# A change to a kernel

A Trainium2 kernel in raw Bass. Each change is traced through the code before it is run; then its result is given, and at the end why.

## The inputs

From the reference program:

~~~python
kernel_name = 'mk_audio_tower_d1_tok_audfeat256_r4_4c1b69'
~~~

The reference program's inputs, by name, type and shape:

~~~text
x: float32 [8, 4, 375]
L0_tok_W1: float32 [64, 4]
L0_tok_b1: float32 [64]
L0_tok_W2: float32 [64, 64]
L0_tok_b2: float32 [64]
L0_tok_W3: float32 [64, 4]
L0_tok_b3: float32 [64]
L0_tok_W4: float32 [64, 64]
L0_tok_b4: float32 [64]
L0_attn_edge_index: int32 [2, 16384]
L0_attn_edge_attr: float32 [16384, 3]
L0_attn_Wq: float32 [64, 64]
L0_attn_bq: float32 [64]
L0_attn_Wk: float32 [64, 64]
L0_attn_bk: float32 [64]
L0_attn_Wv: float32 [64, 64]
L0_attn_bv: float32 [64]
L0_attn_Wo: float32 [64, 64]
L0_attn_bo: float32 [64]
L0_attn_We: float32 [3, 8]
L0_attn_be: float32 [8]
L0_ffn_W_gat: float32 [64, 16]
L0_ffn_att_src: float32 [4, 4]
L0_ffn_att_dst: float32 [4, 4]
L0_ffn_b_gat: float32 [16]
L0_ffn_ln_gamma: float32 [16]
L0_ffn_ln_beta: float32 [16]
L0_ffn_W1: float32 [4, 64, 128]
L0_ffn_b1: float32 [4, 128]
L0_ffn_W2: float32 [4, 128, 64]
L0_ffn_b2: float32 [4, 64]
L0_ffn_edge_index: int32 [2, 262144]
~~~

## The kernel

This version passes the check below. Parts that the changes do not touch are left out, as marked.

~~~python
from contextlib import ExitStack
import numpy as np
import concourse.bass as bass
from concourse import mybir
F32 = mybir.dt.float32
F16 = mybir.dt.float16
BF16 = mybir.dt.bfloat16
I32 = mybir.dt.int32
ALU = mybir.AluOpType
ACT = mybir.ActivationFunctionType
AX = mybir.AxisListType.X
MAX_ALL = bass.bass_isa.ReduceOp.max
B, DIN, L, D = 8, 4, 375, 64
STEPS = 8
H, HD = 8, 8
M = B * L
P = 125
KT = L // P
NT = M // P
GH, EX = 4, 4
GF = GH * EX
HID = 2 * D
E_ATT = 16384
JA = E_ATT // 128
E_GAT = 262144
JG = E_GAT // 128
LAST = M - 1
EPS = 1e-5
NEG = -1e30
MAGIC = 12582912.0
CAP = 104
OWN_PARTS, OWN_KEEP = 4, 40
RANKS = 8
SLOTS = 128 * RANKS
SRC_BITS, TILE_BITS = 12, 5
SKIP = float(P * SLOTS + 72000)
SPLIT, LONG = 80, 96
GROUP = 64
PART, KEEP = 128, 48
NPART = JG // PART
KEPT = NPART * KEEP
HOTS = KEPT // 16
ATTR_AT = 8
FEW = 72
NO_SLOT = float(L * 128)
RES = 2 * GH + GF
Q_PART = (0, 0, 1, 0, 2, 1)
K_PART = (0, 1, 0, 2, 0, 1)
BIAS_ROW = 8 * len(Q_PART)
MAX_ROW = BIAS_ROW + 3
MAX_PARTS = 2
ONES_ROW = 3 * H
def constants():
# ... lines 54 to 63 left out
        for part in range(3):
# ... lines 65 to 71 left out
    fold = np.ascontiguousarray(np.tile(np.eye(32, dtype=np.float32), (4, 1))[:, :NT])
# ... lines 73 to 84 left out
def graph_transformer_block(nc, x, w_step, w_in, w_mix, w_c,
# ... lines 86 to 90 left out
    with ctx:
        def sb(name, shape, dt=F32):
            return ctx.enter_context(nc.sbuf_tensor(name, shape, dt))
        def sem(name):
            return ctx.enter_context(nc.semaphore(name))
        exchange = nc.dram_tensor("exchange", (P * SLOTS, 1), F32, kind="Internal").ap()
        node_rows = nc.dram_tensor("node_rows", (M, GF + GH), F32, kind="Internal").ap()
        beyond_few = nc.dram_tensor("beyond_few", (128, 1), F32, kind="Internal").ap()
        last_edges = nc.dram_tensor("last_edges", (L * 128, 1), F32, kind="Internal").ap()
        edge_rows = nc.dram_tensor("edge_rows", (P * CAP, RES), F32, kind="Internal").ap()
        ps = ctx.enter_context(nc.psum_tensor("ps", [128, 8, 512], F32))
        wstep = sb("wstep", [128, 128])
        win = sb("win", [6, 128])
        wmix = sb("wmix", [128, D])
        wc = sb("wc", [7, D])
# ... lines 106 to 124 left out
        part = sb("part", [128, 1])
# ... lines 126 to 130 left out
        big = sb("big", [128, 8, JG])
        def view(first, at, shape, dt=F32):
            n = int(np.prod(shape))
            flat = big[:, first:8, :].rearrange("p a b -> p (a b)")
            flat = flat[:, at:at + n] if dt is F32 else flat[:, at:at + n // 2].bitcast(dt)
            names = "abcd"[:len(shape)]
            if len(shape) == 1:
                return flat
            return flat.rearrange(f"p ({' '.join(names)}) -> p {' '.join(names)}", **dict(zip(names[1:], shape[1:])))
        h = sb("h", [128, NT, D])
        xn = sb("xn", [128, NT, D])
        sq = sb("sq", [128, NT, D])
# ... lines 143 to 193 left out
        member = sb("member", [128, CAP, NT])
        at_least = tok_x[:, :, :].rearrange("p a b -> p (a b)")[:, 0:NT * CAP].rearrange("p (t c) -> p t c", t=NT)
        spare = member[:, :, :].rearrange("p a b -> p (a b)")
        tgt_key, tgt_list, tgt_val, tgt_slot, tgt_new = (spare[:, k * JA:(k + 1) * JA] for k in range(5))
        tgt_no, tgt_j, tgt_slot_i = (spare[:, k * JA:(k + 1) * JA].bitcast(I32) for k in range(5, 8))
        endf = sb("endf", [128, 2, NT])
        end_idx = sb("end_idx", [128, NT], I32)
        has_real = sb("has_real", [128, NT])
        flags = sb("flags", [128, 5])
        clamped = sb("clamped", [128, NT])
        clampT = sb("clampT", [128, 128])
        got = state[:, :, :].rearrange("p a b -> p (a b)")[:, 0:CAP * (GF + GH)].rearrange(
            "p (c f) -> p c f", f=GF + GH)
# ... lines 207 to 216 left out
        ends = sb("ends", [128, NT, RES])
# ... lines 218 to 226 left out
        gnum = sb("gnum", [128, NT, GF])
        gsq = sb("gsq", [128, NT, GF])
        own_row = sb("own_row", [128, 1])
        gate = sb("gate", [128, NT, EX])
        hid = tok_x[:, 0:EX, :]
        yexp = view(0, 0, [NT, EX, D])
        wide = view(3, 0, [CAP * NT])
        res = view(5, 0, [CAP, RES])
# ... lines 235 to 243 left out
        vec = sem("vec")
# ... lines 245 to 270 left out
        centred = sem("centred")
        squared = sem("squared")
# ... lines 273 to 276 left out
        xn_ready = sem("xn_ready")
# ... lines 278 to 306 left out
        lists_ready = sem("lists_ready")
        hid_full = sem("hid_full")
        hid_ready = sem("hid_ready")
        y_full = sem("y_full")
        y_copied = sem("y_copied")
        exp_in = sem("exp_in")
        exp_out = sem("exp_out")
        res_ready = sem("res_ready")
        res_out = sem("res_out")
        ends_in = sem("ends_in")
        out_ready = sem("out_ready")
        out_done = sem("out_done")
        flags_ready = sem("flags_ready")
        flags_done = sem("flags_done")
        over_own = sem("over_own")
        over_ready = sem("over_ready")
# ... lines 323 to 327 left out
        g_ends_gathered = sem("g_ends_gathered")
# ... lines 329 to 338 left out
        class Own:
            def __init__(self, eng, own):
                self.eng, self.own, self.n = eng, own, 0
            def did(self, ins):
                ins.then_inc(self.own, 1)
                self.n += 1
            def settle(self):
                self.eng.wait_ge(self.own, self.n)
        def take(eng, s, n):
            eng.wait_ge(s, n)
            eng.sem_clear(s)
        def if_lists_overflowed(eng, body):
            eng.wait_ge(over_ready, 1)
            over = eng.value_load(over_i[0:1, 0:1], min_val=0, max_val=1)
            with eng.If(over > 0):
                with eng.Fori(0, E_GAT // GROUP) as i:
                    body(i)
        EARLY = 6
        N_CONSTS = 7
        N_WEIGHTS = 10
        HALF_U = ((0, 2), (64, 0))
        FIRST = [("qk", 0, 0), ("q0", 0, 0), ("k0", 0, 0), ("q1", 0, 0), ("k1", 0, 0), ("score", 0, 0), ("q2", 0, 0),
                 ("score", 1, 0), ("k2", 0, 0), ("score", 2, 0), ("q3", 0, 0), ("score", 3, 0), ("k3", 0, 0),
                 ("score", 4, 0), ("qk", 0, 1), ("score", 5, 0), ("v", 0, 0), ("score", 6, 0),
                 ("score", 7, 0), ("q0", 0, 1), ("k0", 0, 1), ("max0", 0, 0), ("q1", 0, 1), ("k1", 0, 1),
                 ("q2", 0, 1), ("k2", 0, 1), ("q3", 0, 1), ("k3", 0, 1)]
        ASIDE = [[("qk", 2), ("max1", 0)], [("norm1", -1), ("q0", 2)], [("k0", 2), ("onT", -1)], [("q1", 2), ("v", 1)],
                 [("k1", 2), ("out", -1)], [("q2", 2), ("norm0", 0)], [("k2", 2), ("max0", 1)], [("q3", 2), ("k3", 2)]]
        NOT_SHARED = ("score", "exp", "pv", "hist", "owner6", "owner7")
# ... lines 368 to 388 left out
        def shared(seq):
            return sum(kind not in NOT_SHARED for kind, _, _ in seq)
        N_FIRST, N_ZERO, N_TURN = shared(FIRST), shared(order(2, "hist", 0)), shared(order(2, "hist"))
        N_SIX = N_FIRST + N_ZERO + (B - 3) * N_TURN
        N_SEVEN = N_SIX + shared(order(1, "owner6"))
        N_SHARED = N_SEVEN + shared(order(0, "owner7"))
        def first_free_of(n):
            return (misc_free if n % 2 else first_free), n // 2 + 1
        def turns(eng, body):
            body(0, 0, N_FIRST, 2, "hist", 0)
            with eng.Fori(0, B // 2 - 2) as i:
                for par in (1, 0):
                    b = 2 * i + (2 - par)
                    body(b, par, (b - 1) * N_TURN + (N_FIRST + N_ZERO), 2, "hist")
            body(B - 3, 1, N_SIX - N_TURN, 2, "hist")
            body(B - 2, 0, N_SIX, 1, "owner6")
            body(B - 1, 1, N_SEVEN, 0, "owner7")
        @block.sync
        def _(sp):
            sp.dma_start(tgt_i[:, :], att_tgt).then_inc(tgt_in, 16)
            sp.dma_start(iota[:, :], c_iota).then_inc(tgt_in, 16)
            sp.dma_start(part[:, :], c_part).then_inc(tgt_in, 16)
            sp.dma_start(dst_i, gat_dst).then_inc(edges_in, 16)
            sp.dma_start(src_i, gat_src).then_inc(edges_in, 16)
            sp.wait_ge(zeros_set, 2)
            sp.dma_start(last_edges.rearrange("(p l) a -> p (l a)", p=P), own_tab[0:P, 0:KT * 128]).then_inc(last_zeroed, 16)
            sp.dma_start(exchange.rearrange("(p s) a -> p (s a)", p=P), own_tab[0:P, :]).then_inc(exchange_zeroed, 16)
            for a, b_ in ((wmix[:, :], w_mix), (wc[:, :], w_c)):
                sp.dma_start(a, b_).then_inc(mix_in, 16)
            for a, b_ in ((sel[:, :, :, :, :], c_sel), (ext[:, :, :], c_ext), (q_ones[:, :], c_q_ones), (fold[:, :], c_fold),
                          (eyeb[:, :], c_eyeb), (qk_scale[:, :], c_scale), (hot[:, :, :], c_hot)):
                sp.dma_start(a, b_).then_inc(consts_in, 16)
            for a, b_ in ((wqk[:, :], w_qk), (wv[:, :], w_v), (wo[:, :], w_o), (wgat[:, :], w_gat),
                          (w1s[:, :, :], w1), (w2s[:, :, :], w2), (b2s[:, :, :], b2.to_broadcast([128, EX, D])),
                          (lower[:, :], c_lower),
                          (we[:, :, :], w_e.rearrange("(o k) h -> o k h", o=1).to_broadcast([128, 4, H])),
                          (vecs[:, :, :], att_vec.rearrange("(o k) h -> o k h", o=1).to_broadcast([128, 5, GF]))):
                sp.dma_start(a, b_).then_inc(weights_in, 16)
            sp.wait_ge(tgt_listed, 1)
            sp.dma_start(beyond_few, tgt_list[:, FEW:FEW + 1]).then_inc(more_out, 16)
            sp.wait_ge(more_out, 16)
            sp.dma_start(more_row[0:1, :], beyond_few.rearrange("l a -> a l")).then_inc(more_in, 16)
            sp.wait_ge(last_written, 1)
            sp.dma_start(last[0:P, :, :], last_edges.rearrange("(k p l) a -> p k (l a)", k=KT, p=P)).then_inc(last_in, 16)
            with sp.Fori(0, B // 2) as i:
                for par in range(2):
                    for g, done in enumerate((max0_in, max1_in)):
                        sp.wait_ge(maxT_ready, 4 * i + 2 * par + g + 1)
                        for r in range(2):
                            for w in range(2):
                                to, at = 64 * w + MAX_ROW, (2 * w + r) * MAX_PARTS
                                sp.dma_start(qst[to:to + MAX_PARTS, par, 2 * g + r, :], maxT[at:at + MAX_PARTS, g, :]).then_inc(done, 16)
            sp.wait_ge(tab_ready, 1)
            sp.dma_start(node_rows.rearrange("(t p) f -> p t f", p=P), tab[0:P, :, :]).then_inc(tab_out, 16)
            sp.wait_ge(tab_out, 16)
            sp.dma_start(lastrow[:, :], node_rows[LAST:LAST + 1, :].to_broadcast([128, GF + GH])).then_inc(lastrow_in, 16)
            for n, c in enumerate((slice(0, SPLIT), slice(SPLIT, CAP))):
                sp.wait_ge(res_ready, n + 1)
                sp.dma_start(edge_rows.rearrange("(p c) f -> p c f", p=P)[:, c, :], res[0:P, c, :]).then_inc(res_out, 16)
            def group_in(i):
                take(sp, g_next, 1)
                for k, a in enumerate((gat_src, gat_dst)):
                    flat = a.rearrange("(o p) j -> o (p j)", o=1)
                    sp.dma_start(raw_i[:, k, :], flat[:, bass.ds(i * GROUP, GROUP)].to_broadcast([128, GROUP])).then_inc(g_raw_in, 16)
                take(sp, g_res, 1)
                sp.dma_start(edge_rows.rearrange("(p c) f -> p c f", p=P), res[0:P, :, :]).then_inc(g_res_out, 16)
            if_lists_overflowed(sp, group_in)
            sp.wait_ge(out_ready, 1)
            sp.dma_start(out.rearrange("b (k p) d -> p (b k) d", p=P), h[0:P, :, :]).then_inc(out_done, 16)
            sp.wait_ge(out_done, 16)
        @block.gpsimd
        def _(pool):
            pool.memset(xaug[:, :, :], 1.0).then_inc(zeros_set, 1)
            pool.wait_ge(zeros_set, 1)
            pool.memset(own_tab[:, :], 0.0).then_inc(zeros_set, 1)
            def write_last(first, end, done):
                for c in range(first, end):
                    pool.indirect_dma_start(
                        out=last_edges, out_offset=bass.IndirectOffsetOnAxis(ap=tgt_slot_i[:, c:c + 1], axis=0),
                        in_=tgt_val[:, c:c + 1], in_offset=None,
                        bounds_check=L * 128 - 1, oob_is_err=False).then_inc(done, 16)
            pool.wait_ge(tgt_slots_ready, 1)
            pool.wait_ge(last_zeroed, 16)
# ... lines 472 to 479 left out
            def gather_attributes():
                pool.wait_ge(last_ready, 1)
                for k in range(KT):
                    pool.indirect_dma_start(
                        out=attr[0:P, k, :], out_offset=None, in_=att_attr,
                        in_offset=bass.IndirectOffsetOnAxis(ap=last_i[0:P, k:k + 1], axis=0)).then_inc(attr_in, 16)
            pool.wait_ge(slots_ready, 1)
            pool.wait_ge(exchange_zeroed, 16)
# ... lines 488 to 495 left out
            pool.dma_start(own_tab[0:P, :], exchange.rearrange("(p s) a -> p (s a)", p=P)).then_inc(table_in, 16)
            def gather_rows(first, end, done):
                for c in range(first, end):
                    pool.indirect_dma_start(
                        out=got[0:P, c, :], out_offset=None, in_=node_rows,
                        in_offset=bass.IndirectOffsetOnAxis(ap=src_idx[0:P, c:c + 1], axis=0)).then_inc(done, 16)
            def gather_ends(done):
                for t in range(NT):
                    pool.indirect_dma_start(
                        out=ends[0:P, t, :], out_offset=None, in_=edge_rows,
                        in_offset=bass.IndirectOffsetOnAxis(ap=end_idx[0:P, t:t + 1], axis=0)).then_inc(done, 16)
            pool.wait_ge(lists_ready, 1)
            pool.wait_ge(tab_out, 16)
            gather_rows(0, SPLIT, gathered)
            gather_rows(SPLIT, LONG, gathered_late)
            pool.wait_ge(over_ready, 1)
            long_ = pool.value_load(over_i[0:1, 1:2], min_val=0, max_val=1)
            with pool.If(long_ > 0):
                gather_rows(LONG, CAP, long_in)
                pool.wait_ge(long_in, 16 * (CAP - LONG))
            pool.sem_inc(long_gathered, 1)
            pool.wait_ge(res_out, 32)
            gather_ends(ends_in)
            def landed(done, n, tell):
                pool.wait_ge(done, 16 * n)
                pool.dma_reset(range(done.num, done.num + 1))
                pool.sem_clear(done)
                pool.sem_inc(tell, 1)
            def group_rows(i):
                take(pool, g_lists, 1)
                gather_rows(0, GROUP, g_gathered)
                landed(g_gathered, GROUP, g_rows_in)
                take(pool, g_res_out, 16)
                gather_ends(g_ends_gathered)
                landed(g_ends_gathered, NT, g_ends_in)
            if_lists_overflowed(pool, group_rows)
        @block.tensor
        def _(pe):
            pe.wait_ge(tok_in, 64)
            for b in range(B):
# ... lines 536 to 552 left out
            def turn_xn(n):
                pe.wait_ge(xn_ready, n)
                for b in range(B):
                    for k in range(KT):
                        mm = pe.matmul(ps[0:D, b, k * P:(k + 1) * P], xn[0:P, b * KT + k, :], eye[0:P, 0:P],
                                       start=True, stop=True)
                    mm.then_inc(xT_done, 1)
# ... lines 560 to 617 left out
            def scores(c, par, k):
                base, pair = 64 * (k % 2), k // 2
                for t in range(KT):
                    mm = pe.matmul(ps[0:P, t, 0:L], qst[base:base + 64, par, pair, t * P:(t + 1) * P],
                                   kst[base:base + 64, par, pair, :], start=True, stop=True)
                mm.then_inc(score_full, 1)
# ... lines 624 to 637 left out
            def turn(b, par, n, ahead, extra, behind=1):
                for kind, k, off in order(ahead, extra, behind):
# ... lines 640 to 651 left out
                    elif kind == "exp":
                        pe.wait_ge(exp_done, b * H + k + 2)
                        if k in (0, H // 2):
                            pe.wait_ge(max1_in if k else max0_in, (b + 1) * (8 * H))
                        for t in range(KT):
                            mm = pe.matmul(ps[0:P, 3 + t, 0:L], kst[base:base + 64, par, pair, t * P:(t + 1) * P],
# ... lines 658 to 673 left out
            def gat(b):
                pe.wait_ge(xT_ready, B + b + 1)
                for t in range(b * KT, (b + 1) * KT):
                    mm = pe.matmul(ps[0:P, 7, t * GF:(t + 1) * GF], xT[0:D, t * P:(t + 1) * P], wgat[:, :],
                                   start=True, stop=True)
                mm.then_inc(gat_done, 1)
            for b in range(B):
                pe.wait_ge(xn_ready, b + 2)
                if b == 7:
                    pe.wait_ge(xT_ready, B + 1)
                for k in range(KT):
                    mm = pe.matmul(ps[0:D, b % 7, k * P:(k + 1) * P], xn[0:P, b * KT + k, :], eye[0:P, 0:P],
                                   start=True, stop=True)
                mm.then_inc(xT_done, 1)
                if b:
                    gat(b - 1)
            gat(B - 1)
            pe.wait_ge(lists_ready, 1)
            pe.matmul(ps[0:1, 6, 0:128], flags[:, 3:4], eye[:, :], start=True, stop=True)
            pe.matmul(ps[0:1, 6, 128:256], own_list[0:P, LONG:LONG + 1], eye[0:P, :], start=True,
                      stop=True).then_inc(flags_done, 1)
            pe.sem_inc(y_full, EX)
            def hidden(b, e):
                pe.matmul(ps[:, e, 0:L], w1s[:, e, :], xT[:, bass.ds(b * L, L)], start=True, stop=True).then_inc(hid_full, 1)
            def outputs(b, e):
                pe.wait_ge(y_copied, b * EX + e + 1)
                for k in range(KT):
                    mm = pe.matmul(ps[0:P, 4 + e, k * D:(k + 1) * D], hid[:, e, k * P:(k + 1) * P], w2s[:, e, :],
                                   start=True, stop=True)
                mm.then_inc(y_full, 1)
# ... lines 704 to 716 left out
        def _(act):
# ... lines 718 to 737 left out
            def norm_part(n):
                if n == 1:
                    act.wait_ge(centred, 1)
                    act.activation(sq[0:P, :, :], xn[0:P, :, :], ACT.Square).then_inc(squared, 1)
                act.wait_ge(var_ready, n)
                act.activation(stat[0:P, 3, :], stat[0:P, 2, :], ACT.Sqrt).then_inc(std_ready, 1)
                for b in range(B):
                    act.wait_ge(xT_done, (n - 1) * B + b + 1)
                    bank = b if n == 1 else b % 7
                    act.activation(xT[0:D, b * L:(b + 1) * L], ps[0:D, bank, 0:L], ACT.Copy).then_inc(xT_ready, 1)
            norm_part(1)
            def batch_in(b, par):
                act.activation(xb[0:D, par, :], xT[0:D, bass.ds(b * L, L)], ACT.Copy).then_inc(xb_ready, 1)
            def passed(kind, par, n, b, first=False, bank=7, free=misc_free):
                if kind == "qk":
                    act.wait_ge(misc_full, n + 1)
# ... lines 754 to 778 left out
            def row_stats(b, piece):
                for k in range(KT):
                    t = bass.ds(b * KT + k, 1)
                    row, scrap = h[0:P, t, :], sq[0:P, k, :]
                    row = row.rearrange("p a d -> p (a d)")
                    if piece == 0:
                        act.activation(scrap, row, ACT.Copy, scale=-1.0 / D, accum_out=stat[0:P, 0, t]).then_inc(stats_ready, 1)
                    else:
                        act.activation(scrap, row, ACT.Square, bias=stat[0:P, 0, t], accum_out=sums[0:P, t]).then_inc(stats_ready, 1)
            def turn(b, par, n, ahead, extra, behind=1):
                for kind, k, off in order(ahead, extra, behind):
# ... lines 790 to 817 left out
            def hidden(b):
                for e in range(EX):
                    act.wait_ge(hid_full, b * EX + e + 1)
                    act.wait_ge(y_full, b * EX + e + 1)
                    act.activation(hid[:, e, :], ps[:, e, 0:L], ACT.Gelu).then_inc(hid_ready, 1)
            with act.Fori(0, EARLY) as b:
                hidden(b)
            def exponentials(n, out_, in_):
                act.wait_ge(exp_in, n)
                act.activation(out_, in_, ACT.Exp).then_inc(exp_out, 1)
# ... lines 828 to 831 left out
            def group_exponentials(i):
                take(act, g_exp_in, 1)
                act.activation(expo[0:P, :, :, :], expo[0:P, :, :, :], ACT.Exp).then_inc(g_exp_out, 1)
                take(act, g_exp_in, 1)
                act.activation(wts[0:P, 0:2, :, :], wts[0:P, 0:2, :, :], ACT.Exp).then_inc(g_exp_out, 1)
            if_lists_overflowed(act, group_exponentials)
            exponentials(3, wts[0:P, :, :, :], wts[0:P, :, :, :])
            act.wait_ge(centred, 2)
            act.activation(gsq[0:P, :, :], gnum[0:P, :, :], ACT.Square).then_inc(squared, 1)
            act.wait_ge(var_ready, 3)
            act.activation(stat[0:P, 3, :], stat[0:P, 2, :], ACT.Sqrt).then_inc(std_ready, 1)
            exponentials(4, gate[0:P, :, :], gate[0:P, :, :])
        @block.vector
        def _(v):
            own = Own(v, vec)
            did, settle = own.did, own.settle
            def bc(ap, axis, shape):
                return ap.unsqueeze(axis).to_broadcast(shape)
            v.memset(state[:, :, :], 0.0).then_inc(state_zeroed, 1)
# ... lines 851 to 905 left out
            v.wait_ge(more_own, 1)
            v.tensor_scalar(more_i[:, :], more_top[:, :], 0.0, None, ALU.is_gt).then_inc(more_ready, 1)
            settle()
            for r in range(KEEP // 8):
# ... lines 910 to 969 left out
            def hot_block(i, par):
                v.tensor_tensor(hot_own[:, par, 0:P, :], bc(own_h[:, bass.ds(i * 16, 16)], 1, [128, P, 16]),
                                hot[:, 0:P, :], ALU.is_equal)
                v.tensor_tensor(hot_tile[:, par, :, :], bc(tile_h[:, bass.ds(i * 16, 16)], 1, [128, 32, 16]),
                                hot[:, 0:32, :], ALU.is_equal).then_inc(hot_ready, 1)
# ... lines 975 to 978 left out
            settle()
            did(v.tensor_scalar(lastf[0:P, 1, :], lastf[0:P, 0, :], 0.0, None, ALU.is_gt))
            v.tensor_scalar(last_i[0:P, :], lastf[0:P, 0, :], -1.0, 0.0, ALU.add, ALU.max).then_inc(last_ready, 1)
            v.memset(vv[:, :, :, :], 0.0)
            v.memset(xb[D:D + 1, :, :], 1.0)
            v.memset(onT[D:D + 1, :], 1.0).then_inc(ones_set, 1)
            def normalise(n, squares_n, x_, c_, width, mean_row):
                r3 = [P, NT, width]
                did(v.tensor_reduce(stat[0:P, 0, :], x_, AX, ALU.add))
                settle()
                did(v.tensor_scalar(stat[0:P, 1, :], stat[0:P, 0, :], 1.0 / width, None, ALU.mult))
                settle()
                v.tensor_tensor(c_, x_, bc(stat[0:P, 1, :], 2, r3), ALU.subtract).then_inc(centred, 1)
                v.wait_ge(squared, squares_n)
                did(v.tensor_reduce(stat[0:P, 0, :], mean_row, AX, ALU.add))
                settle()
                v.tensor_scalar(stat[0:P, 2, :], stat[0:P, 0, :], 1.0 / width, EPS, ALU.mult, ALU.add).then_inc(var_ready, 1)
                v.wait_ge(std_ready, n)
                did(v.reciprocal(stat[0:P, 1, :], stat[0:P, 3, :]))
                settle()
                ins = v.tensor_tensor(c_, c_, bc(stat[0:P, 1, :], 2, r3), ALU.mult)
                return ins
            v.wait_ge(h_ready, 3)
            normalise(1, 1, h[0:P, :, :], xn[0:P, :, :], D, sq[0:P, :, :]).then_inc(xn_ready, 1)
            v.wait_ge(attr_in, 16 * KT)
            v.wait_ge(weights_in, 16 * N_WEIGHTS)
            for k in range(KT):
                for i in range(3):
                    did(v.scalar_tensor_tensor(out=bias[0:P, k, :], in0=we[0:P, i, :], scalar=attr[0:P, k, i:i + 1],
                                               in1=we[0:P, 3, :] if i == 0 else bias[0:P, k, :],
# ... lines 1009 to 1012 left out
            def three_parts(out_parts, value, left, last_sem):
                did(v.tensor_copy(out_parts(0), value))
                settle()
                did(v.tensor_tensor(left, value, out_parts(0), ALU.subtract))
                settle()
                did(v.tensor_copy(out_parts(1), left))
                settle()
                v.tensor_tensor(out_parts(2), left, out_parts(1), ALU.subtract).then_inc(last_sem, 1)
            three_parts(lambda c: bparts[0:P, :, :, c], bias[0:P, :, :], nrest[0:P, :, :], bparts_ready)
            v.wait_ge(biasT_done, 1)
# ... lines 1023 to 1030 left out
            def quarter_round(r):
                best = [own_some[:, q * OWN_KEEP + 8 * r:q * OWN_KEEP + 8 * r + 8] for q in range(OWN_PARTS)]
                for q in range(OWN_PARTS):
                    did(v.max(best[q], quarters[q]))
                settle()
                for q in range(OWN_PARTS):
                    did(v.match_replace(quarters[q], best[q], quarters[q], -1.0))
                settle()
            def owner_round(c):
                did(v.max(own_list[0:P, c:c + 8], own_some))
                settle()
                did(v.match_replace(own_some, own_list[0:P, c:c + 8], own_some, -1.0))
                settle()
            def decode(ready):
                did(v.tensor_scalar(own_list[0:P, :], own_list[0:P, :], 0.0, None, ALU.max))
                settle()
                did(v.tensor_copy(own_int[0:P, :], own_list[0:P, :]))
                did(v.tensor_scalar(keep[0:P, :], own_list[0:P, :], 0.0, None, ALU.is_le))
                settle()
                did(v.tensor_scalar(own_tmp_i[0:P, 0, :], own_int[0:P, :], SRC_BITS, 2 ** TILE_BITS - 1,
                                    ALU.logical_shift_right, ALU.bitwise_and))
                did(v.tensor_scalar(own_tmp_i[0:P, 1, :], own_int[0:P, :], 2 ** SRC_BITS - 1, None, ALU.bitwise_and))
                settle()
                did(v.scalar_tensor_tensor(out=seg[0:P, :], in0=keep[0:P, :], scalar=-64.0, in1=own_tmp_i[0:P, 0, :],
                                           op0=ALU.mult, op1=ALU.add))
                did(v.tensor_scalar(src_idx[0:P, :], own_tmp_i[0:P, 1, :], -1.0, 0.0, ALU.add, ALU.max))
                settle()
                yield
                did(v.memset(keep[0:P, 0:1], 0.0))
                did(v.tensor_tensor(keep[0:P, 1:CAP], seg[0:P, 1:CAP], seg[0:P, 0:CAP - 1], ALU.is_equal))
                did(v.tensor_tensor(member[0:P, :, :], bc(seg[0:P, :], 2, [P, CAP, NT]),
                                    bc(iota[0:P, 0:NT], 1, [P, CAP, NT]), ALU.is_equal))
                yield
                did(v.tensor_tensor(at_least[0:P, :, :], bc(seg[0:P, :], 1, [P, NT, CAP]),
                                    bc(iota[0:P, 0:NT], 2, [P, NT, CAP]), ALU.is_ge))
                settle()
                yield
                did(v.tensor_scalar(keep[0:P, :], keep[0:P, :], -1.0, -NEG, ALU.add, ALU.mult))
                did(v.tensor_reduce(endf[0:P, 0, :], at_least[0:P, :, :], AX, ALU.add))
                did(v.tensor_scalar(own_row[0:P, :], part[0:P, :], float(CAP) / RANKS, None, ALU.mult))
                settle()
                did(v.tensor_tensor(has_real[0:P, 0:NT - 1], endf[0:P, 0, 0:NT - 1], endf[0:P, 0, 1:NT], ALU.is_gt))
                did(v.tensor_scalar(has_real[0:P, NT - 1:NT], endf[0:P, 0, NT - 1:NT], 0.0, None, ALU.is_gt))
                did(v.tensor_scalar(endf[0:P, 1, :], endf[0:P, 0, :], -1.0, 0.0, ALU.add, ALU.max))
                settle()
                yield
                v.tensor_scalar(end_idx[0:P, :], endf[0:P, 1, :], own_row[0:P, 0:1], None, ALU.add).then_inc(ready, 1)
            def owner_steps():
                v.wait_ge(table_in, 16)
                for r in range(OWN_KEEP // 8):
                    quarter_round(r)
                    yield
                did(v.tensor_reduce(flags[0:P, 1:2], own_tab[0:P, :], AX, ALU.max))
                for c in range(0, CAP, 8):
                    owner_round(c)
                    if c % 40 == 32:
                        yield
                did(v.tensor_reduce(flags[0:P, 2:3], own_some, AX, ALU.max))
                settle()
                did(v.tensor_reduce(flags[:, 3:4], flags[:, 0:3], AX, ALU.max))
                settle()
                did(v.tensor_tensor(flags[:, 3:4], flags[:, 3:4], flags[:, 4:5], ALU.max))
                settle()
                v.sem_inc(flags_ready, 1)
                yield
                yield from decode(lists_ready)
            owner_work = owner_steps()
            def make_parts(b, written):
                v.wait_ge(*written)
                v.tensor_tensor(rest[:, :], qk32[:, :], parts[:, 0, :], ALU.subtract).then_inc(cut, 1)
                v.wait_ge(cut, 2 * b + 1)
                v.tensor_copy(parts[:, 1, :], rest[:, :]).then_inc(cut, 1)
                v.wait_ge(cut, 2 * b + 2)
                v.tensor_tensor(parts[:, 2, :], rest[:, :], parts[:, 1, :], ALU.subtract).then_inc(parts_ready, 1)
            def passed(kind, par, n, b, bank=7, free=misc_free):
                if kind == "qk":
# ... lines 1107 to 1111 left out
                elif kind in ("max0", "max1"):
# ... lines 1113 to 1117 left out
                    v.wait_ge(ncut, 2 * b + g + 1)
                    v.tensor_tensor(low, top, high, ALU.subtract).then_inc(negmax_ready, 1)
                    v.wait_ge(misc_full, n + 1)
                    v.tensor_copy(maxT[:, g, :], ps[0:MAX_PARTS * H // 2, bank, 0:L]).then_inc(maxT_ready, 1)
# ... lines 1122 to 1139 left out
            def maxima(c, k):
                v.wait_ge(score_full, c * H + k + 1)
                v.tensor_reduce(negmax[0:P, :, k], ps[0:P, 0:3, 0:L], AX, ALU.max, negate=True).then_inc(max_done, 1)
# ... lines 1143 to 1184 left out
            def by_head(ap):
                return ap.rearrange("p t (h e) -> p t h e", h=GH)
# ... lines 1187 to 1201 left out
            def target_scores():
                for g in range(GH):
                    did(v.tensor_tensor(wide3, member[0:P, :, :], bc(adst[0:P, :, g], 1, [P, CAP, NT]), ALU.mult))
                    settle()
                    did(v.tensor_reduce(adst_e[0:P, :, g], wide3, AX, ALU.add))
                    settle()
            target_scores()
            def expert_outputs(b):
                for e in range(EX):
                    v.wait_ge(y_full, b * EX + e + EX + 1)
                    v.tensor_tensor(yexp[0:P, bass.ds(b * KT, KT), e, :],
                                    ps[0:P, 4 + e, 0:KT * D].rearrange("p (k d) -> p k d", k=KT),
                                    bc(b2s[0:P, e, :], 1, [P, KT, D]), ALU.add).then_inc(y_copied, 1)
            v.sem_inc(y_copied, EX)
            with v.Fori(0, EARLY) as b:
# ... lines 1217 to 1223 left out
            def clamped_scores():
                did(v.tensor_tensor(e_clamp, adst[0:P, :, :], bc(lastrow[0:P, GF:GF + GH], 1, r4), ALU.add))
                did(v.tensor_scalar(endf[0:P, 0, :], clamped[0:P, :], 0.0, None, ALU.is_gt))
                settle()
                did(v.scalar_tensor_tensor(out=e_clamp, in0=e_clamp, scalar=0.2, in1=e_clamp, op0=ALU.mult, op1=ALU.max))
                did(v.tensor_scalar(endf[0:P, 0, :], endf[0:P, 0, :], -1.0, -NEG, ALU.add, ALU.mult))
                settle()
                did(v.tensor_tensor(e_clamp, e_clamp, bc(endf[0:P, 0, :], 2, r4), ALU.add))
                settle()
                did(v.tensor_tensor(mask, e_self, e_clamp, ALU.max))
            clamped_scores()
            def edge_sums(c0, c1, ask_exp):
                n, c = c1 - c0, slice(c0, c1)
                d0 = max(c0, 1)
                d, before = slice(d0, c1), slice(d0 - 1, c1 - 1)
                def so_far(ap, start):
                    return ap[:, c0 - 1:c0] if c0 else start
                did(v.tensor_tensor(score[0:P, c, :], got[0:P, c, GF:GF + GH], adst_e[0:P, c, :], ALU.add))
# ... lines 1242 to 1269 left out
            def ask_exp(n):
                v.sem_inc(exp_in, 1)
                v.wait_ge(exp_out, n)
            v.wait_ge(gathered, 16 * SPLIT)
            edge_sums(0, SPLIT, lambda: ask_exp(1))
            v.sem_inc(res_ready, 1)
            v.wait_ge(gathered_late, 16 * (LONG - SPLIT))
            v.wait_ge(long_gathered, 1)
            edge_sums(SPLIT, CAP, lambda: ask_exp(2))
            v.sem_inc(res_ready, 1)
            with v.Fori(EARLY, B) as b:
                expert_outputs(b)
            v.wait_ge(ends_in, 16 * NT)
            settle()
            def ask_group_exp():
                settle()
                v.sem_inc(g_exp_in, 1)
                take(v, g_exp_out, 1)
            r4 = [P, NT, GH]
# ... lines 1289 to 1406 left out
            did(v.reciprocal(e_real, e_real))
            settle()
            did(v.tensor_tensor(by_head(gnum[0:P, :, :]), by_head(gnum[0:P, :, :]), bc(e_real, 3, r44), ALU.mult))
            settle()
            did(v.tensor_tensor(gnum[0:P, :, :], gnum[0:P, :, :], bc(vecs[0:P, 2, :], 1, r16), ALU.add))
            settle()
            did(normalise(3, 2, gnum[0:P, :, :], gnum[0:P, :, :], GF, gsq[0:P, :, :]))
            settle()
            did(v.tensor_tensor(gnum[0:P, :, :], gnum[0:P, :, :], bc(vecs[0:P, 3, :], 1, r16), ALU.mult))
            settle()
            did(v.tensor_tensor(gnum[0:P, :, :], gnum[0:P, :, :], bc(vecs[0:P, 4, :], 1, r16), ALU.add))
            settle()
            did(v.tensor_reduce(s1[0:P, :, :], gnum[0:P, :, :].rearrange("p t (h e) -> p t e h", h=GH), AX, ALU.add))
# ... lines 1420 to 1432 left out
            did(v.tensor_tensor(ties, ties, first, ALU.mult))
            v.tensor_tensor(gate[0:P, :, :], sc, bc(stat[0:P, 0, :], 2, [P, NT, EX]), ALU.subtract).then_inc(exp_in, 1)
            settle()
            did(v.tensor_tensor(beats, beats, ties, ALU.add))
# ... lines 1437 to 1444 left out
            did(v.tensor_reduce(stat[0:P, 0, :], gate[0:P, :, :], AX, ALU.add))
            settle()
            did(v.reciprocal(stat[0:P, 1, :], stat[0:P, 0, :]))
            settle()
            did(v.tensor_tensor(gate[0:P, :, :], gate[0:P, :, :], bc(stat[0:P, 1, :], 2, [P, NT, EX]), ALU.mult))
            settle()
            v.wait_ge(y_copied, B * EX + EX)
            for e in range(EX):
                did(v.tensor_tensor(yexp[0:P, :, e, :], yexp[0:P, :, e, :], bc(gate[0:P, :, e], 2, [P, NT, D]), ALU.mult))
            settle()
            for e in range(EX):
                ins = v.tensor_tensor(h[0:P, :, :], h[0:P, :, :], yexp[0:P, :, e, :], ALU.add)
                if e < EX - 1:
                    did(ins)
                    settle()
                else:
                    ins.then_inc(out_ready, 1)
_ARGS = ("x", "w_step", "w_in", "w_mix", "w_c", "att_tgt", "att_attr", "w_qk", "w_v", "w_o", "w_e",
         "w_gat", "att_vec", "w1", "b2", "w2", "gat_src", "gat_dst")
def layouts(x, L0_tok_W1, L0_tok_b1, L0_tok_W2, L0_tok_b2, L0_tok_W3, L0_tok_b3, L0_tok_W4, L0_tok_b4,
            L0_attn_edge_index, L0_attn_edge_attr, L0_attn_Wq, L0_attn_bq, L0_attn_Wk, L0_attn_bk, L0_attn_Wv,
            L0_attn_bv, L0_attn_Wo, L0_attn_bo, L0_attn_We, L0_attn_be, L0_ffn_W_gat, L0_ffn_att_src,
            L0_ffn_att_dst, L0_ffn_b_gat, L0_ffn_ln_gamma, L0_ffn_ln_beta, L0_ffn_W1, L0_ffn_b1, L0_ffn_W2,
            L0_ffn_b2, L0_ffn_edge_index):
    cat = np.concatenate
    z = np.zeros((D, D), np.float32)
    step = cat([cat([L0_tok_W2.T, z], 1), cat([z, L0_tok_W2.T], 1)], 0)
    one_half = cat([L0_tok_W1.T, L0_tok_b1[None], L0_tok_b2[None]], 0)
    wv = np.zeros((D + 1, H, HD + 1), np.float32)
    wv[:D, :, :HD] = L0_attn_Wv.reshape(D, H, HD)
    wv[D, :, :HD] = L0_attn_bv.reshape(H, HD)
    wv[D, :, HD] = 1
    w1 = cat([L0_ffn_W1, L0_ffn_b1[:, None, :]], 1)
    return {
        "x": x,
        "w_step": step,
        "w_in": cat([one_half, one_half], 1),
        "w_mix": cat([L0_tok_W4.T, L0_tok_W4.T], 0),
        "w_c": cat([L0_tok_W3.T, L0_tok_b3[None], L0_tok_b4[None], L0_tok_b4[None]], 0),
        "att_tgt": L0_attn_edge_index[1].reshape(128, JA),
        "att_attr": L0_attn_edge_attr,
        "w_qk": cat([cat([L0_attn_Wq, L0_attn_bq[None]], 0), cat([L0_attn_Wk, L0_attn_bk[None]], 0)], 1),
        "w_v": wv.reshape(D + 1, (HD + 1) * H),
        "w_o": cat([L0_attn_Wo, L0_attn_bo[None]], 0),
        "w_e": cat([L0_attn_We, L0_attn_be[None]], 0),
        "w_gat": L0_ffn_W_gat,
        "att_vec": np.stack([L0_ffn_att_src.reshape(-1), L0_ffn_att_dst.reshape(-1), L0_ffn_b_gat,
                             L0_ffn_ln_gamma, L0_ffn_ln_beta]),
        "w1": np.transpose(w1, (1, 0, 2)),
        "b2": L0_ffn_b2[None],
        "w2": np.transpose(L0_ffn_W2, (1, 0, 2)),
        "gat_src": L0_ffn_edge_index[0].reshape(128, JG),
        "gat_dst": L0_ffn_edge_index[1].reshape(128, JG),
    }
def kernel(**inputs):
# ... lines 1500 to 1505 left out
    for name, a in laid.items():
        a = np.ascontiguousarray(a)
        arrays[f"in_{name}"] = a
        args[name] = nc.dram_tensor(f"in_{name}", a.shape, mybir.dt.from_np(a.dtype), kind="ExternalInput").ap()
    out = nc.dram_tensor("out_dram", (B, L, D), F32, kind="ExternalOutput").ap()
# ... lines 1511 to 1514 left out
~~~

## The check

Each version is built for the chip and then run in the instruction-level simulator with its race detector on. The run must end, and the outputs must be finite and agree with the reference within bounds. A version can fail by a data race, a semaphore race, a deadlock, NaN or inf, wrong values, a read of memory that it has not written, or a refusal by the build. The simulator fills memory that was never written with NaN and refuses most reads of bytes that still belong to an earlier tile.

## Change 1, to the kernel above

~~~diff
--- before.py
+++ after.py
@@ -35,6 +35,7 @@
 SRC_BITS, TILE_BITS = 12, 5
 SKIP = float(P * SLOTS + 72000)
 SPLIT, LONG = 80, 96
+UPPER = 12
 GROUP = 64
 PART, KEEP = 128, 48
 NPART = JG // PART
@@ -96,6 +97,7 @@
         exchange = nc.dram_tensor("exchange", (P * SLOTS, 1), F32, kind="Internal").ap()
         node_rows = nc.dram_tensor("node_rows", (M, GF + GH), F32, kind="Internal").ap()
         beyond_few = nc.dram_tensor("beyond_few", (128, 1), F32, kind="Internal").ap()
+        upper_rows = nc.dram_tensor("upper_rows", (P * SPLIT, RES), F32, kind="Internal").ap()
         last_edges = nc.dram_tensor("last_edges", (L * 128, 1), F32, kind="Internal").ap()
         edge_rows = nc.dram_tensor("edge_rows", (P * CAP, RES), F32, kind="Internal").ap()
         ps = ctx.enter_context(nc.psum_tensor("ps", [128, 8, 512], F32))
@@ -197,6 +199,7 @@
         tgt_key, tgt_list, tgt_val, tgt_slot, tgt_new = (spare[:, k * JA:(k + 1) * JA] for k in range(5))
         tgt_no, tgt_j, tgt_slot_i = (spare[:, k * JA:(k + 1) * JA].bitcast(I32) for k in range(5, 8))
         endf = sb("endf", [128, 2, NT])
+        upper_idx = sb("upper_idx", [128, NT], I32)
         end_idx = sb("end_idx", [128, NT], I32)
         has_real = sb("has_real", [128, NT])
         flags = sb("flags", [128, 5])
@@ -313,6 +316,7 @@
         exp_out = sem("exp_out")
         res_ready = sem("res_ready")
         res_out = sem("res_out")
+        res_late_out = sem("res_late_out")
         ends_in = sem("ends_in")
         out_ready = sem("out_ready")
         out_done = sem("out_done")
@@ -353,7 +357,7 @@
             with eng.If(over > 0):
                 with eng.Fori(0, E_GAT // GROUP) as i:
                     body(i)
-        EARLY = 6
+        EARLY = 7
         N_CONSTS = 7
         N_WEIGHTS = 10
         HALF_U = ((0, 2), (64, 0))
@@ -442,9 +446,12 @@
             sp.dma_start(node_rows.rearrange("(t p) f -> p t f", p=P), tab[0:P, :, :]).then_inc(tab_out, 16)
             sp.wait_ge(tab_out, 16)
             sp.dma_start(lastrow[:, :], node_rows[LAST:LAST + 1, :].to_broadcast([128, GF + GH])).then_inc(lastrow_in, 16)
-            for n, c in enumerate((slice(0, SPLIT), slice(SPLIT, CAP))):
-                sp.wait_ge(res_ready, n + 1)
-                sp.dma_start(edge_rows.rearrange("(p c) f -> p c f", p=P)[:, c, :], res[0:P, c, :]).then_inc(res_out, 16)
+            by_owner = edge_rows.rearrange("(p c) f -> p c f", p=P)
+            sp.wait_ge(res_ready, 1)
+            sp.dma_start(upper_rows.rearrange("(p c) f -> p c f", p=P), res[0:P, 0:SPLIT, :]).then_inc(res_out, 16)
+            sp.dma_start(by_owner[:, 0:SPLIT, :], res[0:P, 0:SPLIT, :]).then_inc(res_late_out, 16)
+            sp.wait_ge(res_ready, 2)
+            sp.dma_start(by_owner[:, SPLIT:CAP, :], res[0:P, SPLIT:CAP, :]).then_inc(res_late_out, 16)
             def group_in(i):
                 take(sp, g_next, 1)
                 for k, a in enumerate((gat_src, gat_dst)):
@@ -453,9 +460,11 @@
                 take(sp, g_res, 1)
                 sp.dma_start(edge_rows.rearrange("(p c) f -> p c f", p=P), res[0:P, :, :]).then_inc(g_res_out, 16)
             if_lists_overflowed(sp, group_in)
-            sp.wait_ge(out_ready, 1)
-            sp.dma_start(out.rearrange("b (k p) d -> p (b k) d", p=P), h[0:P, :, :]).then_inc(out_done, 16)
-            sp.wait_ge(out_done, 16)
+            for half in range(2):
+                t = slice(half * NT // 2, (half + 1) * NT // 2)
+                sp.wait_ge(out_ready, half + 1)
+                sp.dma_start(out.rearrange("b (k p) d -> p (b k) d", p=P)[:, t, :], h[0:P, t, :]).then_inc(out_done, 16)
+            sp.wait_ge(out_done, 32)
         @block.gpsimd
         def _(pool):
             pool.memset(xaug[:, :, :], 1.0).then_inc(zeros_set, 1)
@@ -499,11 +508,11 @@
                     pool.indirect_dma_start(
                         out=got[0:P, c, :], out_offset=None, in_=node_rows,
                         in_offset=bass.IndirectOffsetOnAxis(ap=src_idx[0:P, c:c + 1], axis=0)).then_inc(done, 16)
-            def gather_ends(done):
-                for t in range(NT):
+            def gather_ends(first, end, done, table=edge_rows, idx=end_idx):
+                for t in range(first, end):
                     pool.indirect_dma_start(
-                        out=ends[0:P, t, :], out_offset=None, in_=edge_rows,
-                        in_offset=bass.IndirectOffsetOnAxis(ap=end_idx[0:P, t:t + 1], axis=0)).then_inc(done, 16)
+                        out=ends[0:P, t, :], out_offset=None, in_=table,
+                        in_offset=bass.IndirectOffsetOnAxis(ap=idx[0:P, t:t + 1], axis=0)).then_inc(done, 16)
             pool.wait_ge(lists_ready, 1)
             pool.wait_ge(tab_out, 16)
             gather_rows(0, SPLIT, gathered)
@@ -514,8 +523,10 @@
                 gather_rows(LONG, CAP, long_in)
                 pool.wait_ge(long_in, 16 * (CAP - LONG))
             pool.sem_inc(long_gathered, 1)
-            pool.wait_ge(res_out, 32)
-            gather_ends(ends_in)
+            pool.wait_ge(res_out, 16)
+            gather_ends(UPPER, NT, ends_in, upper_rows, upper_idx)
+            pool.wait_ge(res_late_out, 32)
+            gather_ends(0, UPPER, ends_in)
             def landed(done, n, tell):
                 pool.wait_ge(done, 16 * n)
                 pool.dma_reset(range(done.num, done.num + 1))
@@ -526,7 +537,7 @@
                 gather_rows(0, GROUP, g_gathered)
                 landed(g_gathered, GROUP, g_rows_in)
                 take(pool, g_res_out, 16)
-                gather_ends(g_ends_gathered)
+                gather_ends(0, NT, g_ends_gathered)
                 landed(g_ends_gathered, NT, g_ends_in)
             if_lists_overflowed(pool, group_rows)
         @block.tensor
@@ -688,7 +699,7 @@
                 if b:
                     gat(b - 1)
             gat(B - 1)
-            pe.wait_ge(lists_ready, 1)
+            pe.wait_ge(flags_ready, 1)
             pe.matmul(ps[0:1, 6, 0:128], flags[:, 3:4], eye[:, :], start=True, stop=True)
             pe.matmul(ps[0:1, 6, 128:256], own_list[0:P, LONG:LONG + 1], eye[0:P, :], start=True,
                       stop=True).then_inc(flags_done, 1)
@@ -836,8 +847,6 @@
                 act.activation(wts[0:P, 0:2, :, :], wts[0:P, 0:2, :, :], ACT.Exp).then_inc(g_exp_out, 1)
             if_lists_overflowed(act, group_exponentials)
             exponentials(3, wts[0:P, :, :, :], wts[0:P, :, :, :])
-            act.wait_ge(centred, 2)
-            act.activation(gsq[0:P, :, :], gnum[0:P, :, :], ACT.Square).then_inc(squared, 1)
             act.wait_ge(var_ready, 3)
             act.activation(stat[0:P, 3, :], stat[0:P, 2, :], ACT.Sqrt).then_inc(std_ready, 1)
             exponentials(4, gate[0:P, :, :], gate[0:P, :, :])
@@ -982,14 +991,19 @@
             v.memset(vv[:, :, :, :], 0.0)
             v.memset(xb[D:D + 1, :, :], 1.0)
             v.memset(onT[D:D + 1, :], 1.0).then_inc(ones_set, 1)
-            def normalise(n, squares_n, x_, c_, width, mean_row):
+            def normalise(n, x_, c_, width, mean_row):
                 r3 = [P, NT, width]
                 did(v.tensor_reduce(stat[0:P, 0, :], x_, AX, ALU.add))
                 settle()
                 did(v.tensor_scalar(stat[0:P, 1, :], stat[0:P, 0, :], 1.0 / width, None, ALU.mult))
                 settle()
                 v.tensor_tensor(c_, x_, bc(stat[0:P, 1, :], 2, r3), ALU.subtract).then_inc(centred, 1)
-                v.wait_ge(squared, squares_n)
+                if n == 1:
+                    v.wait_ge(squared, 1)
+                else:
+                    v.wait_ge(centred, 2)
+                    did(v.tensor_tensor(mean_row, c_, c_, ALU.mult))
+                    settle()
                 did(v.tensor_reduce(stat[0:P, 0, :], mean_row, AX, ALU.add))
                 settle()
                 v.tensor_scalar(stat[0:P, 2, :], stat[0:P, 0, :], 1.0 / width, EPS, ALU.mult, ALU.add).then_inc(var_ready, 1)
@@ -999,7 +1013,7 @@
                 ins = v.tensor_tensor(c_, c_, bc(stat[0:P, 1, :], 2, r3), ALU.mult)
                 return ins
             v.wait_ge(h_ready, 3)
-            normalise(1, 1, h[0:P, :, :], xn[0:P, :, :], D, sq[0:P, :, :]).then_inc(xn_ready, 1)
+            normalise(1, h[0:P, :, :], xn[0:P, :, :], D, sq[0:P, :, :]).then_inc(xn_ready, 1)
             v.wait_ge(attr_in, 16 * KT)
             v.wait_ge(weights_in, 16 * N_WEIGHTS)
             for k in range(KT):
@@ -1091,9 +1105,16 @@
                 settle()
                 did(v.tensor_tensor(flags[:, 3:4], flags[:, 3:4], flags[:, 4:5], ALU.max))
                 settle()
-                v.sem_inc(flags_ready, 1)
                 yield
                 yield from decode(lists_ready)
+                v.wait_ge(lists_ready, 1)
+                did(v.tensor_scalar(flags[0:P, 1:2], endf[0:P, 0, UPPER:UPPER + 1], float(SPLIT), None, ALU.is_gt))
+                did(v.tensor_scalar(own_row[0:P, :], part[0:P, :], float(SPLIT) / RANKS, None, ALU.mult))
+                settle()
+                did(v.tensor_tensor(flags[0:P, 3:4], flags[0:P, 3:4], flags[0:P, 1:2], ALU.max))
+                did(v.tensor_scalar(upper_idx[0:P, :], endf[0:P, 1, :], float(SPLIT - 1), own_row[0:P, 0:1], ALU.min, ALU.add))
+                settle()
+                v.sem_inc(flags_ready, 1)
             owner_work = owner_steps()
             def make_parts(b, written):
                 v.wait_ge(*written)
@@ -1279,6 +1300,10 @@
             v.sem_inc(res_ready, 1)
             with v.Fori(EARLY, B) as b:
                 expert_outputs(b)
+            v.wait_ge(y_copied, B * EX + EX)
+            for e in range(1, EX):
+                did(v.tensor_tensor(yexp[0:P, :, e, :], yexp[0:P, :, e, :], yexp[0:P, :, 0, :], ALU.subtract))
+            did(v.tensor_tensor(h[0:P, :, :], h[0:P, :, :], yexp[0:P, :, 0, :], ALU.add))
             v.wait_ge(ends_in, 16 * NT)
             settle()
             def ask_group_exp():
@@ -1410,7 +1435,7 @@
             settle()
             did(v.tensor_tensor(gnum[0:P, :, :], gnum[0:P, :, :], bc(vecs[0:P, 2, :], 1, r16), ALU.add))
             settle()
-            did(normalise(3, 2, gnum[0:P, :, :], gnum[0:P, :, :], GF, gsq[0:P, :, :]))
+            did(normalise(3, gnum[0:P, :, :], gnum[0:P, :, :], GF, gsq[0:P, :, :]))
             settle()
             did(v.tensor_tensor(gnum[0:P, :, :], gnum[0:P, :, :], bc(vecs[0:P, 3, :], 1, r16), ALU.mult))
             settle()
@@ -1448,17 +1473,17 @@
             settle()
             did(v.tensor_tensor(gate[0:P, :, :], gate[0:P, :, :], bc(stat[0:P, 1, :], 2, [P, NT, EX]), ALU.mult))
             settle()
-            v.wait_ge(y_copied, B * EX + EX)
-            for e in range(EX):
-                did(v.tensor_tensor(yexp[0:P, :, e, :], yexp[0:P, :, e, :], bc(gate[0:P, :, e], 2, [P, NT, D]), ALU.mult))
-            settle()
-            for e in range(EX):
-                ins = v.tensor_tensor(h[0:P, :, :], h[0:P, :, :], yexp[0:P, :, e, :], ALU.add)
-                if e < EX - 1:
-                    did(ins)
+            for half in range(2):
+                t = slice(half * NT // 2, (half + 1) * NT // 2)
+                for e in range(1, EX):
+                    did(v.tensor_tensor(yexp[0:P, t, e, :], yexp[0:P, t, e, :], bc(gate[0:P, t, e], 2, [P, NT // 2, D]), ALU.mult))
+                for e in range(1, EX):
                     settle()
-                else:
-                    ins.then_inc(out_ready, 1)
+                    ins = v.tensor_tensor(h[0:P, t, :], h[0:P, t, :], yexp[0:P, t, e, :], ALU.add)
+                    if e < EX - 1:
+                        did(ins)
+                    else:
+                        ins.then_inc(out_ready, 1)
 _ARGS = ("x", "w_step", "w_in", "w_mix", "w_c", "att_tgt", "att_attr", "w_qk", "w_v", "w_o", "w_e",
          "w_gat", "att_vec", "w1", "b2", "w2", "gat_src", "gat_dst")
 def layouts(x, L0_tok_W1, L0_tok_b1, L0_tok_W2, L0_tok_b2, L0_tok_W3, L0_tok_b3, L0_tok_W4, L0_tok_b4,
~~~

### Trace

1. The diff in order.
 - `UPPER = 12`.
 - DRAM `upper_rows`, 125*80 rows of 24 floats.
 - SBUF `upper_idx` [128, 24] int32, 96 bytes per partition.
 - Semaphore `res_late_out`.
 - `EARLY` 6 to 7.
 - SP: result columns 0:80 go to `upper_rows` (`res_out`) and to `edge_rows` (`res_late_out`), columns 80:104 to `edge_rows` (`res_late_out`). The output leaves in two halves.
 - Pool: `gather_ends` takes a range, a table and an index tile.
 - PE waits on `flags_ready` instead of `lists_ready`.
 - ACT loses one Square; `normalise` squares on Vector for n = 3.
 - `owner_steps` adds a flag, a new `own_row` and `upper_idx`, and moves the `flags_ready` increment.
 - Vector subtracts expert 0 from experts 1 to 3 and adds expert 0 into `h` early. The final combine runs in halves over three experts.

2. `upper_idx` values. `at_least` counts list entries with `seg >= t`, so `endf[0, t]` is the number of entries in tiles t and above. `v.max` rounds emit keys in descending order and the tile bits lie above the source bits, so high tiles come first. The last entry of tile t sits at `endf[0,t] - 1`, which is `endf[1,t]`. For t >= 12 that is at most `endf[0,12] - 1`. If `endf[0,12] > 80`, `flags[0:P,1:2]` becomes 1 and is maxed into column 3, requesting the overflow path; otherwise the position is at most 79. Old `own_row` is `part * 13` and serves rows 104 apart, so part is 8p; `part * 10` is 80p. The largest index is 124*80 + 79 = 9999, inside 10000 rows. The `min` also bounds an overflowing list.

3. Do the new owner instructions read settled bytes? `end_idx` is written with `.then_inc(ready, 1)`, not through `did`, and reads `own_row`. The added `v.wait_ge(lists_ready, 1)` covers that read before `own_row` is overwritten. `endf` was settled inside `decode`. A `settle()` separates the `own_row` and flag-column writes from the `upper_idx` and maximum instructions, and another precedes `v.sem_inc(flags_ready, 1)`. `upper_idx` uses one immediate and one [P,1] fp32 scalar, a per-partition operand the Vector engine accepts.

4. Is the tail of the generator issued? The yields are 5 quarter rounds, 2 at c = 32 and 72, 1 before `decode`, and 4 within it, the same count as before. The tail follows `yield from decode` with no yield between, so the resume that issues `end_idx` also issues it. The stepping code in `turn` is left out, but the number of steps is unchanged.

5. PE now waits `flags_ready` 1, reached only after the final column 3. `lists_ready` was met on the way, so `own_list` is final too. Could Vector be waiting on PE there? The tail waits only on `lists_ready` and its own counter, both raised by Vector. Other users of `flags_ready`, if any, are in left-out lines.

6. Who orders `upper_idx` before the Pool gather? Pool's `lists_ready` wait is too early for it. Pool also waits `over_ready` and then `res_out` 16; the latter follows `res_ready` 1, which Vector raises after `edge_sums(0, SPLIT)`, later in program order than the settled tail. That closes it.

7. DRAM tables. SP waits `res_ready` 1, then starts the upper write and the first edge write; after `res_ready` 2, the second edge write. `res_out` gets 16 from one DMA, and `res_late_out` 32 from two. Pool waits the full 16 before reading `upper_rows` and the full 32 before reading `edge_rows`. The DMA page says only the full count means that all data landed; 32 is the full sum here, so neither partial completion can satisfy it. Lower tiles may end anywhere in 0..103, and both column ranges are present. `ends_in` receives 12*16 + 12*16 = 384 = `16 * NT`.

8. May the overflow path overwrite a table in use? Vector waits `ends_in` 384 before the group work. The last twelve gathers follow both waits in step 7, so all three early reads of `res` are complete. Group calls pass `0, NT` with the default `edge_rows` and `end_idx`. Whether left-out group code uses the old `own_row` value cannot be seen; `decode` itself recomputes it.

9. `EARLY = 7`. Vector and ACT run trips 0..6 early; Vector's printed `Fori(EARLY, B)` then runs b = 7. At b = 7, e = 3 it waits `y_full` 28 + 3 + 5 = 36, which is 4 seeded plus 32 matmul groups. `y_copied` reaches 4 + 32 = 36. PE's and ACT's second loops are in left-out lines, so their bounds are not judged. Bank 6 carries flags before expert 2 outputs; the expert seed `v.sem_inc(y_copied, EX)` still gates those outputs.

10. Early subtraction. After `wait_ge(y_copied, 36)`, every `yexp` write has completed. Experts 1, 2, 3 are each overwritten while expert 0 is only read, so the four instructions have disjoint outputs. `settle()` after the `ends_in` wait completes them. `yexp` covers 6144 floats, exactly rows 0..2 of `big`; `wide` starts at row 3 and `res` at row 5, so nothing overlaps.

11. Does the sum keep its value? The old result is h + sum of g_e*y_e. The new one is h + y_0 + sum over e = 1..3 of g_e*(y_e - y_0), equal when the gates sum to 1. Gate is reduced over experts, the reciprocal taken and gate multiplied by it, so the sum is 1 up to rounding, even for masked gates.

12. `normalise(3)`: printed calls are n = 1 and n = 3, and the removed ACT wait was also `centred` 2. The Vector instruction raises `centred` from 1 to 2 and the wait follows, so in-place `gnum` is complete. Squares into `gsq` are settled before the reduction, and the later multiply writes `gnum` after that settle. The removed ACT Square leaves `squared` at 1, waited only for n = 1. ACT still waits `var_ready` 3 before its Sqrt, and `std_ready` 3 still follows. Both square inputs are one SBUF tile in one quadrant.

13. Final halves. `0*24//2 = 0`, `1*24//2 = 12`, `2*24//2 = 24`: slices 0:12 and 12:24. Gate was settled. In each half three products are issued, then `settle()` precedes every add, so add e = 2 sees add e = 1 complete. The e = 3 add raises `out_ready` to 1, then 2. SP sends columns 0:12 while Vector writes columns 12:24; the bytes are disjoint. The last wait, 32, covers both DMAs. In `out`, b strides 375*64 and k strides 125*64, so the merged (b k) axis slices cleanly.

14. The riskiest new access is Pool reading `upper_idx` and `upper_rows`; `pool.wait_ge(res_out, 16)`, behind Vector's settled tail, closes it. The residual risks are left-out uses of `EARLY`, `own_row` and `flags_ready`. No printed line shows a fault, so the forecast is a pass.

Verdict before the run: it passes the check (chance of passing: 87 in 100).

### Result

The version passed the check.

## Why change 1 passed

A near version failed with a data race:

~~~text
RaceCondition: Single-core race (core 0)
WRITE(endf) without proper synchronization with prior op READ(endf) which is DVE instruction #777, but this WRITE is only synchronized with DVE instructions through #776.
Prior Instruction I-5786 : DVE TensorScalarPtr out=[dt.int32@end_idx_set:[[24, 125], [1, 24]]] in=[dt.float32@endf_set+24:[[48, 125], [1, 24]], dt.float32@own_row_set:[[1, 125], [1, 1]]] op0=AluOpType.add reverse0=False op1=AluOpType.bypass reverse1=False apply_transpose=False is_tensor_scalar_addr=False is_scalar_tensor_tensor=False is_tensor_tensor_scan=False negate_second_output=False  update:S[lists_ready]++1
[cut]
~~~

From that version to this one (the hunks that bear on the fault; 5 others are left out):

~~~diff
--- before.py
+++ after.py
@@ -1105,7 +1108,12 @@
                 yield
                 yield from decode(lists_ready)
-                did(v.tensor_scalar(endf[0:P, 1, 0:1], endf[0:P, 0, UPPER:UPPER + 1], float(SPLIT), None, ALU.is_gt))
-                settle()
-                v.tensor_tensor(flags[0:P, 3:4], flags[0:P, 3:4], endf[0:P, 1, 0:1], ALU.max).then_inc(flags_ready, 1)
+                v.wait_ge(lists_ready, 1)
+                did(v.tensor_scalar(flags[0:P, 1:2], endf[0:P, 0, UPPER:UPPER + 1], float(SPLIT), None, ALU.is_gt))
+                did(v.tensor_scalar(own_row[0:P, :], part[0:P, :], float(SPLIT) / RANKS, None, ALU.mult))
+                settle()
+                did(v.tensor_tensor(flags[0:P, 3:4], flags[0:P, 3:4], flags[0:P, 1:2], ALU.max))
+                did(v.tensor_scalar(upper_idx[0:P, :], endf[0:P, 1, :], float(SPLIT - 1), own_row[0:P, 0:1], ALU.min, ALU.add))
+                settle()
+                v.sem_inc(flags_ready, 1)
             owner_work = owner_steps()
             def make_parts(b, written):
~~~

The weak spot is the tail after `yield from decode(lists_ready)`. The last instruction of `decode` reads `endf[0:P, 1, :]` and `own_row`, and signals only `lists_ready`, through `.then_inc(ready, 1)`. It does not go through `did`, so a `settle()` issued directly after it, which waits on `vec`, does not cover it.

The near version then wrote `endf[0:P, 1, 0:1]` with no wait on `lists_ready`. The message names the pair: a WRITE of `endf` against the earlier READ at `endf_set+24`, instruction #777, with synchronization only through #776. That read carries `update:S[lists_ready]++1`.

The passing version adds `v.wait_ge(lists_ready, 1)` before the tail and puts the comparison in `flags[0:P, 1:2]`, leaving `endf` unwritten. The wait is still needed, because the tail overwrites `own_row`, which the same instruction reads.

The deciding rule comes from the message: a write by a DVE compute instruction must be synchronized with an earlier DVE compute instruction's read of the same bytes. `settle()` does not supply this for an instruction that signals only another semaphore and is issued after the last one that went through `did`. The VectorE page measures stale same-engine read-after-write without a semaphore; it does not measure this write-after-read case, so the near version's effect on a chip is not shown.

The trace in hindsight. The forecast was right. Step 3 decided it: it saw that `end_idx` is not issued through `did` and that the `lists_ready` wait covers its read before `own_row` changes. The recount holds: largest index 124*80 + 79 = 9999, 24*16 = 384 on `ends_in`, 36 on `y_full` and `y_copied`, 5 + 2 + 1 + 4 = 12 yields. Steps 4, 5, 8 and 9 left doubts on omitted lines: the stepping in `turn`, other users of `flags_ready`, the group code's use of `own_row`, and the second loops' bounds with bank 6. The run settles these for the checked inputs, except that it does not show whether the overflow path ran.

To carry over. When instructions are appended after one that signals its own semaphore instead of the running counter, check that they are synchronized through that instruction, for example by a wait on that semaphore, before overwriting anything it reads; a wait on the counter's present value does not include it.
